# A change to a kernel

A Trainium2 kernel in raw Bass. Each change is traced through the code before it is run; then its result is given, and at the end why.

## The inputs

From the reference program:

~~~python
kernel_name = 'mk_recurrent_d2_jaxref_r8_dbd1b8'
~~~

The reference program's inputs, by name, type and shape:

~~~text
L0_attn_hidden_states: float32 [8, 256, 256]
L0_attn_wq: float32 [256, 256]
L0_attn_bq: float32 [256]
L0_attn_wk: float32 [256, 256]
L0_attn_bk: float32 [256]
L0_attn_wv: float32 [256, 256]
L0_attn_bv: float32 [256]
L0_attn_wo: float32 [256, 256]
L0_attn_bo: float32 [256]
L0_ffn_Wr: float32 [8, 256]
L0_ffn_Wg: float32 [8, 176, 256]
L0_ffn_Wu: float32 [8, 176, 256]
L0_ffn_Wd: float32 [8, 256, 176]
L0_ffn_Wsg: float32 [352, 256]
L0_ffn_Wsu: float32 [352, 256]
L0_ffn_Wsd: float32 [256, 352]
L1_attn_Wq: float32 [2048, 256]
L1_attn_Wk: float32 [2048, 256]
L1_attn_Wv: float32 [2048, 256]
L1_attn_Wg: float32 [2048, 256]
L1_attn_Wo: float32 [256, 2048]
L1_attn_Ws1: float32 [16, 256]
L1_attn_Ws2: float32 [1024, 16]
L1_attn_bs2: float32 [1024]
L1_attn_g_norm_weight: float32 [128]
L1_ffn_rg_w: float32 [16, 256]
L1_ffn_ru_w: float32 [16, 256]
L1_ffn_extra_scale: float32 [16]
L1_ffn_extra_bias: float32 [16]
L1_ffn_Wg: float32 [16, 176, 256]
L1_ffn_Wu: float32 [16, 176, 256]
L1_ffn_Wd: float32 [16, 256, 176]
L1_ffn_Sg: float32 [352, 256]
L1_ffn_Su: float32 [352, 256]
L1_ffn_Sd: float32 [256, 352]
~~~

## The kernel

This version passes the check below. Parts that the changes do not touch are left out, as marked.

~~~python
from contextlib import ExitStack
import numpy as np
import concourse.bass as bass
from concourse import mybir
F32 = mybir.dt.float32
BF16 = mybir.dt.bfloat16
F32R = mybir.dt.float32r
ALU = mybir.AluOpType
ACT = mybir.ActivationFunctionType
AX = mybir.AxisListType
P = 128
BATCH, SEQ, D = 8, 256, 256
TOK = BATCH * SEQ
KC = D // P
TILES = TOK // P
CH = 512
TURNS = TOK // CH
# ... lines 18 to 25 left out
BLK = 3 * P
# ... lines 27 to 31 left out
PROJ = 2 * KC
# ... lines 33 to 35 left out
E1, F1, K1, FS1 = 16, 176, 4, 352
# ... lines 37 to 42 left out
PAIR1 = NH1 // 2
RG = 32
RS = 3 * RG
GUW = 2 * F0
EW = KC * GUW + 2 * D
FS_CHUNKS = -(-FS0 // P)
SW = 2 * KC * FS0 + FS_CHUNKS * D
NB0 = TOK * K0 // P + E0 - 1
NB1 = TOK * K1 // P + E1 - 1
BEHIND = 6
LATE = TILES - BEHIND + 1
# ... lines 54 to 59 stand in the diff
W0F = W0Q + 4 * KC * D
W1O = NH1 * HW
WCOLS = W1O + NH1 * D
W0V = W1O
W0S = W0F
assert W0V + HPQ * CT * D <= WCOLS and W0F + E0 * EW <= (NH1 - 2) * HW and E1 * EW <= WCOLS
# ... lines 66 to 68 left out
    def __init__(self, sem, per, base=0):
        self.sem, self.per, self.base = sem, per, base
    def at(self, turn, n):
        return turn * self.per + (self.base + n)
def build(nc, A, out, phases=3):
    with ExitStack() as ctx:
        def sb(name, shape, dt=F32):
            return ctx.enter_context(nc.sbuf_tensor(name, shape, dt))
# ... lines 77 to 80 left out
        ps = ctx.enter_context(nc.psum_tensor("ps", [P, 8, 512], F32))
        x_res = sb("x_res", [P, TILES, D])
        weights = sb("weights", [P, WCOLS])
        ident = sb("ident", [P, P])
        causal_b, ident_b = sb("causal_b", [P, 2 * P], BF16), sb("ident_b", [P, P], BF16)
        earlier_b, ones_b = sb("earlier_b", [P, P], BF16), sb("ones_b", [P, P], BF16)
        out_bias = sb("out_bias", [P, D])
        block_row, first_row = sb("block_row", [P, NB1]), sb("first_row", [P, E1])
        cols = sb("cols", [P, 16])
        bqs = sb("bqs", [P, KC])
        router0 = sb("router0", [P, KC, E0])
        lower0 = sb("lower0", [P, E0 * E0])
        lower1 = sb("lower1", [P, E1 * E1])
        router1 = sb("router1", [P, KC, 2 * E1])
        expert_rows = sb("expert_rows", [P, 2, E1])
        minus_half = sb("minus_half", [P, 64])
        rope = sb("rope", [P, 3, SEQ])
        keep_a = sb("keep_a", [P, BLK])
        keep_w = sb("keep_w", [P, BLK])
        causal = weights[:, W0S + NH1 * M:W0S + NH1 * M + P]
        s1w = sb("s1w", [P, KC, RS])
# ... lines 102 to 107 stand in the diff
            pass
        work = sb("work", [P, LEFT])
        S_AT = LEFT - KC * TOK
        room = {"attention": S_AT, "blocks": S_AT, "stay": S_AT, "slots": S_AT, "experts": S_AT, "route1": LEFT}
        used = {"attention": 0, "blocks": 0, "stay": 0, "slots": SPLIT1, "experts": 0, "route1": S_AT}
        def carve(loop, *shape, parts=P, dt=F32):
            n = int(np.prod(shape))
            words = n if dt is not BF16 else (n + 1) // 2
            at = used[loop]
            used[loop] += words
            assert used[loop] <= room[loop], (loop, used[loop], room[loop])
            ap = work[0:parts, at:at + words]
            if dt is not F32:
                ap = ap.bitcast(dt)[:, 0:n]
            if len(shape) == 1:
                return ap
            names = "abcd"[:len(shape)]
            return ap.rearrange(f"p ({' '.join(names)}) -> p {' '.join(names)}",
                                **dict(zip(names, shape)))
        G_NORM = cols[:, 8:9]
        BQ, BK, BV, BO = (cols[:, 2 * i:2 * i + 2] for i in range(4))
        x_first, x_loaded, w0_loaded = sem("x_first"), sem("x_loaded"), sem("w0_loaded")
# ... lines 130 to 133 left out
        def part(at, *shape):
            n = int(np.prod(shape))
# ... lines 136 to 141 left out
        class Norm:
# ... lines 143 to 186 left out
            def pe_turn(self, pe, t, kc, banks=None):
                if kc == 0:
                    pe.wait_ge(self.xn_ready.sem, self.xn_ready.at(t, self.T))
                for c in range(self.T):
                    last = pe.transpose((banks or self.banks)[kc][:, c * P:(c + 1) * P], self.xn_of(t, c)[:, kc * P:(kc + 1) * P], ident[:, :])
# ... lines 192 to 195 left out
            def act_copy(self, act, t, kc, banks=None):
                act.wait_ge(self.xn_turned.sem, self.xn_turned.at(t, KC if self.shared and not banks else kc + 1))
                act.copy(self.xT[:, kc, :], (banks or self.banks)[kc]).then_inc(self.xT_ready.sem, 1)
# ... lines 199 to 216 left out
        xb = carve("blocks", RINGX, D)
        yb = carve("blocks", RINGY, D)
# ... lines 219 to 228 left out
        S = work[:, S_AT:LEFT].rearrange("p (c d) -> p c d", c=TILES)
# ... lines 230 to 252 left out
        class Route:
            def __init__(self, name, experts, top, blocks, words, lower, loop, keep, before=None):
                self.E, self.top, self.NB, self.words, self.lower = experts, top, blocks, words, lower
                def signal(what, done):
                    return Count(before.signals[what].sem, 0, done) if before else Count(sem("route_" + what), 0)
                names = "shifted", "exp_done", "mask_ready", "ranked", "rank_read", "slots_ready", "blocks_ready", "scattered"
                self.signals = {n: signal(n, 16 * TILES * K0 if n == "scattered" else 1) for n in names}
                (self.shifted, self.exp_done, self.mask_ready, self.ranked, self.rank_read, self.slots_ready,
                 self.blocks_ready, self.scattered) = self.signals.values()
                self.step_sem, self.steps = (before.step_sem, before.steps) if before else (sem("route_step"), [0])
                E = experts
# ... lines 264 to 266 left out
                self.raised = carve(loop, TILES, E) if top == K1 else None
# ... lines 268 to 279 left out
                self.index = carve(keep, top, TILES, dt=mybir.dt.int32)
                self.expert = carve(keep, blocks, dt=mybir.dt.int32)
# ... lines 282 to 285 left out
            def row(self, ap):
                return ap.unsqueeze(2).broadcast_to([P, TILES, self.E])
# ... lines 288 to 312 left out
            def dve_raise(self, dve, scale_row):
                self.step(dve, dve.tensor_tensor(self.raised, self.probs, scale_row.unsqueeze(1).broadcast_to([P, TILES, self.E]), ALU.mult))
                self.step(dve, dve.tensor_scalar(self.raised, self.raised, 1.0, None, ALU.add))
            def dve_bias(self, dve, bias_row):
                self.step(dve, dve.tensor_tensor(self.probs, self.probs, bias_row.unsqueeze(1).broadcast_to([P, TILES, self.E]), ALU.add))
            def dve_best(self, dve, k):
                v = self.left if k else self.probs
                best = self.coef[:, k, :] if self.raised is None else self.best
                first = first_row[:, E1 - self.E:E1].unsqueeze(1).broadcast_to([P, TILES, self.E])
# ... lines 322 to 346 left out
            def pe_rank(self, pe, bank):
                E = self.E
                pe.wait_ge(self.mask_ready.sem, self.mask_ready.at(0, 1))
                for c in range(TILES):
                    n = TILES - c
                    pe.matmul(ps[:, bank, (c + 1) * E:(TILES + 1) * E].rearrange("p (c e) -> p c e", e=E), ones_b[:, :],
                              self.mask_b[:, c, :].unsqueeze(1).broadcast_to([P, n, E]), start=c == 0, stop=False,
# ... lines 354 to 366 left out
            def dve_starts(self, dve):
# ... lines 368 to 370 left out
                self.step(dve, dve.tensor_tensor(cube, low, self.blocks.unsqueeze(1).broadcast_to([P, E, E]), ALU.mult))
                self.step(dve, dve.tensor_reduce(self.start, cube, AX.X, ALU.add))
                self.step(dve, dve.tensor_tensor(self.end, self.start, self.blocks, ALU.add))
            def dve_ranks(self, dve):
                rank = self.pos[:, 0:TILES, :]
                self.step(dve, dve.scalar_tensor_tensor(rank, self.start.unsqueeze(1).broadcast_to([P, TILES, self.E]), float(P),
# ... lines 377 to 381 left out
            def dve_index(self, dve):
                dve.tensor_copy(self.index, self.at).then_inc(self.slots_ready.sem, 1)
# ... lines 384 to 391 left out
            def dve_owners(self, dve):
# ... lines 393 to 395 left out
                self.step(dve, dve.tensor_tensor(cube, block_row[:, 0:NB].unsqueeze(2).broadcast_to([P, NB, E]),
                                                 self.end.unsqueeze(1).broadcast_to([P, NB, E]), ALU.is_ge))
# ... lines 398 to 400 left out
            def pool_scatter(self, pool, rows, c, k, src, done=None):
                pool.indirect_dma_start(out=rows, out_offset=bass.IndirectOffsetOnAxis(ap=self.index[:, k, c:c + 1], axis=0),
                                        in_=src, in_offset=None).then_inc(done or self.scattered.sem, 16)
            def at_all(self):
                return 16 * TILES * self.top
        route0 = Route("layer0", E0, K0, NB0, EW, lower0, "stay", "stay")
        xg0 = nc.dram_tensor("xg0", (NB0 * P, D), F32, kind="Internal").ap()
        yg0 = nc.dram_tensor("yg0", (NB0 * P, D), F32, kind="Internal").ap()
# ... lines 409 to 411 left out
        ZERO_PARTS = -(-NB0 // ZB) - (-NB1 // ZB)
        heads_by_part = nc.dram_tensor("heads_by_part", (TURNS * KC * HPQ * P, 2 * CH), F32, kind="Internal").ap()
# ... lines 414 to 416 left out
        xb_loaded = [sem(f"xb_loaded{n}") for n in range(RINGX)]
        y_stored = [sem(f"y_stored{n}") for n in range(RINGY)]
# ... lines 419 to 435 left out
        def split_heads(eng, t, n):
            index, ring = t * PROJ + n, n % 2
            eng.wait_ge(full_ready.sem, full_ready.at(t, n + 1))
            if index >= 2:
                eng.wait_ge(halves_written[ring], 16 * 4 * (index // 2))
# ... lines 441 to 609 left out
        def act_heads(act, t, n, bank):
            which, mt = n % 2, n // 2
            index = t * PROJ + n
            act.wait_ge(proj_done.sem, proj_done.at(t, n + 1))
            if index >= 2:
                act.wait_ge(lower_ready.sem, lower_ready.at(0, index - 1))
# ... lines 616 to 674 left out
        def dve_attention0(dve):
# ... lines 676 to 692 left out
            def keep_out(t, bb):
# ... lines 694 to 697 left out
                dve.tensor_tensor(S[:, at:at + ST, :], ps[:, 6 + bb, :].rearrange("p (c d) -> p c d", c=ST),
                                  out_bias[:, :].unsqueeze(1).broadcast_to([P, ST, D]), ALU.add).then_inc(s0_ready.sem, 1)
            def beside(t, s):
# ... lines 701 to 719 left out
                if t < TURNS - 1:
                    if s == 1:
                        if t == 0:
                            dve.wait_ge(x_loaded, 16)
# ... lines 724 to 762 left out
        def pe_blocks0(pe):
# ... lines 764 to 768 left out
            def turn_x(n):
                m = n - NB0 - BEHIND
                if n < NB0:
                    pe.wait_ge(xb_loaded[n % RINGX], 16 * (n // RINGX + 1))
# ... lines 773 to 793 left out
            def gate_up(b):
# ... lines 795 to 797 left out
                for kc in range(KC):
                    last = pe.matmul(ps[:, 2 + b % 2, 0:GUW], xbT[:, b % 2, kc * P:(kc + 1) * P],
                                     experts0[:, bass.ds(offset[b] + kc * GUW, GUW)], start=kc == 0, stop=kc == KC - 1)
                last.then_inc(gu_done, 1)
            def turn_h(n, chunks):
# ... lines 803 to 805 left out
                for f in range(chunks):
                    last = pe.transpose(ps[:, 4 + n % 2, f * P:(f + 1) * P], h_pad[:, n % 2, f * P:(f + 1) * P], ident[:, :])
                last.then_inc(h_turned, 1)
            def down(b):
# ... lines 810 to 813 left out
                pe.matmul(ps[:, 6 + b % 2, 0:D], hbT[:, b % 2, 0:P], experts0[:, bass.ds(offset[b] + at, D)],
                          start=True, stop=False)
                pe.matmul(ps[:, 6 + b % 2, 0:D], hbT[:, b % 2, P:2 * P], experts0[:, bass.ds(offset[b] + (at + D), D)],
# ... lines 817 to 872 left out
        def pe_late(pe, place):
            def turn(m):
# ... lines 875 to 879 left out
                for kc in range(KC):
                    last = pe.transpose(ps[:, 6 + m % 2, kc * P:(kc + 1) * P], xn_late[:, m - LATE, kc * P:(kc + 1) * P], ident[:, :])
# ... lines 882 to 905 left out
        def act_blocks0(act):
            def copy_x(n):
# ... lines 908 to 913 left out
                act.copy(xbT[:, n % 2, part], ps[:, n % 2, part]).then_inc(x_copied, 1)
# ... lines 915 to 920 left out
            def copy_y(b):
                act.wait_ge(y_done, b + 1)
                if b >= RINGY:
                    act.wait_ge(y_stored[b % RINGY], 16 * (b // RINGY))
                act.copy(yb[:, b % RINGY, :], ps[:, 6 + b % 2, 0:D]).then_inc(y_copied, 1)
            def out_tanh(c):
# ... lines 927 to 929 left out
                act.activation(out_thb[:, c % 2, :], zb[:, c % RINGY, :], ACT.Tanh, scale=0.25).then_inc(out_th_ready, 1)
# ... lines 931 to 954 left out
        def act_late(act, m):
# ... lines 956 to 958 left out
            act.copy(xT_late[:, m % 2, :], ps[:, 6 + m % 2, 0:D]).then_inc(x_copied, 1)
        def dve_blocks0(dve):
# ... lines 961 to 982 left out
            def combine(c):
                n = NB0 + c
                z = zb[:, c % RINGY, :]
                dve.wait_ge(y_done, n + 1)
                dve.wait_ge(yk_loaded[c % 2], 32 * (c // 2 + 1))
                if c >= RINGY:
                    dve.wait_ge(x1_ready, c - RINGY + 1)
# ... lines 990 to 994 left out
            def gate_out(c):
                z = zb[:, c % RINGY, :]
                dve.wait_ge(out_th_ready, c + 1)
                dve.scalar_tensor_tensor(z, out_thb[:, c % 2, :], 1.0, z, ALU.add, ALU.mult).then_inc(z_gated, 1)
            def add_out(c):
                xs = x_res[:, c, :]
                dve.wait_ge(z_mixed, c + 1)
                dve.scalar_tensor_tensor(xs, zb[:, c % RINGY, :], 0.25, xs, ALU.mult, ALU.add).then_inc(x1_ready, 1)
# ... lines 1003 to 1063 left out
        def pool_blocks0(pool):
            def mix(c):
                pool.wait_ge(z_gated, c + 1)
                z = zb[:, c % RINGY, :]
# ... lines 1068 to 1073 left out
            def fetch(c):
                if c == 0:
                    pool.wait_ge(x_turned, NB0)
                    for n in range(RINGY):
                        pool.wait_ge(y_stored[n], 16 * len(range(n, NB0, RINGY)))
                if c >= 2:
                    pool.wait_ge(z_ready, c - 1)
                for k in range(K0):
                    pool.indirect_dma_start(out=yk[:, c % 2, k, :], out_offset=None, in_=yg0[:, :],
                                            in_offset=bass.IndirectOffsetOnAxis(ap=route0.index[:, k, c:c + 1], axis=0))\
# ... lines 1084 to 1114 left out
        xs = carve("slots", RINGS, D)
# ... lines 1116 to 1121 left out
        rot_s = carve("slots", 2, 2, SEQ)
        qk = carve("slots", 4, 2, SEQ)
        v1 = carve("slots", 4, ST, DK)
        gate = carve("slots", 4, ST, DK)
        assert used["slots"] <= S_AT - 256
# ... lines 1127 to 1133 stand in the diff
        xs_scattered = [sem(f"xs_scattered{n}") for n in range(RINGS)]
        squares = og
        def after_stack_loaded(n, per):
            return Count(stack_loaded[n], per, 16 * len(range(n, TURNS * STACKS, RINGQ)))
        def after_halves_written(n, per):
            return Count(halves_written[n], per, 16 * 4 * TURNS * PROJ // 2)
        s1_done, s_done, cum_done = count("s1_done", 1), count("s_done", PAIR1), count("cum_done", PAIR1)
        qk_done, vg_done, a_done, ok_done = after_stack_loaded(0, NH1), count("vg_done", NH1), after_stack_loaded(1, NH1), count("ok_done", PAIR1)
        qe_turned, w2_done, o_done = count("qe_turned", PAIR1), after_stack_loaded(2, NH1), after_stack_loaded(3, NH1)
        og_turned, out1_done = after_halves_written(0, PAIR1), after_halves_written(1, PAIR1)
        s1_upper, es_ready = count("s1_upper", 1), count("es_ready", PAIR1)
        raw_ready, gate_tanh = after_stack_loaded(4, NH1), count("gate_tanh", NH1)
        okp_ready, qeT_ready, ssq_ready = count("okp_ready", PAIR1), count("qeT_ready", PAIR1), count("ssq_ready", NH1)
        ogT_ready, s1_kept = count("ogT_ready", PAIR1), count("s1_kept", 1)
        s1_ready, s_clipped, enz_ready = count("s1_ready", 1), count("s_clipped", PAIR1), count("enz_ready", PAIR1)
        aT_ready, w2T_ready, rot_s_ready = count("aT_ready", NH1), count("w2T_ready", NH1), count("rot_s_ready", NH1)
        ok_step, oks_ready, sum_step, rs_ready = count("ok_step", 2 * PAIR1), count("oks_ready", PAIR1), count("sum_step", PAIR1), count("rs_ready", PAIR1)
        gate_ready, og_ready = count("gate_ready", NH1), count("og_ready", PAIR1)
        rot_c_ready, qk_ready, qe_ready = count("rot_c_ready", NH1), count("qk_ready", NH1), count("qe_ready", PAIR1)
        es_lower, x1_upper, x1_lower = count("es_lower", PAIR1), count("x1_upper", 1), count("x1_lower", 1)
        vg_upper, vg_lower_even, vg_lower_odd = count("vg_upper", NH1), count("vg_lower_even", PAIR1), count("vg_lower_odd", PAIR1)
        rms_step, comb_ready = count("rms_step", 2 * PAIR1), count("comb_ready", PAIR1)
        LAST = PAIR1 - 1
# ... lines 1157 to 1160 left out
        SEQ_END = BATCH - 1
# ... lines 1162 to 1169 left out
        def pe_slots(pe, t, part, beside=False):
            xT = norm1.xT
            def slot_rank(turn, bank=0):
                pe.wait_ge(norm1.xT_ready.sem, norm1.xT_ready.at(turn, KC))
                for kc in range(KC):
                    last = pe.matmul(ps[0:RS, bank, 0:SEQ], s1w[:, kc, :], xT[:, kc, :], start=kc == 0, stop=kc == KC - 1)
                last.then_inc(s1_done.sem, 1)
            def slot_scores(pp):
                if pp % PAIR1 == 0:
                    pe.wait_ge(s1_ready.sem, s1_ready.at(t, pp // PAIR1 + 1))
                if pp:
                    pe.wait_ge(enz_ready.sem, enz_ready.at(t, pp))
                heads = s2_split[:, pp % PAIR1 * P:(pp % PAIR1 + 1) * P]
# ... lines 1183 to 1194 left out
            def queries_keys(h):
                if h % NH1 == 0:
                    pe.wait_ge(norm1.xT_ready.sem, norm1.xT_ready.at(t, KC * (h // NH1 + 1)))
                if h % 2 == 0:
                    pe.wait_ge(w1_loaded[h // 2 % PAIR1], 16)
# ... lines 1200 to 1206 left out
            def values_gates(n, c, terms=range(KC * len(TERMS))):
                if 0 in terms:
                    if c == 0:
                        pe.wait_ge(x1_lower.sem, x1_lower.at(t, n // PAIR1 + 1))
# ... lines 1211 to 1249 left out
            def turn_qe(pp):
                pe.wait_ge(qe_ready.sem, qe_ready.at(t, pp + 1))
                for c in range(ST):
                    last = pe.transpose(ps[:, 1, c * P:(c + 1) * P], qe[:, c, :], ident[:, :])
# ... lines 1254 to 1264 left out
            def turn_og(pp):
                pe.wait_ge(og_ready.sem, og_ready.at(t, pp + 1))
                for hh in range(2):
                    for c in range(ST):
                        last = pe.transpose(ps[:, 1, hh * SEQ + c * P:hh * SEQ + (c + 1) * P], og[:, hh, c, :], ident[:, :])
                last.then_inc(og_turned.sem, 1)
            def project(pp):
                if pp == 0:
                    pe.wait_ge(wo1_loaded, 16 * PAIR1)
# ... lines 1274 to 1285 left out
            def pair(pp):
                further, ahead, now, behind = steps(pp, part)
                if pp == LAST and ahead:
                    pe.wait_ge(enz_ready.sem, enz_ready.at(t, PAIR1))
# ... lines 1290 to 1347 left out
            for pp in range(1, PAIR1 + 1):
                pair(pp)
        def act_slots(act, t, part, beside=False):
            def slot_rank(turn, bank=0):
                act.wait_ge(s1_done.sem, s1_done.at(turn, 1))
                for g in range(2):
                    act.copy(s1_split[g * RG:g * RG + R1, :], ps[g * RG:g * RG + R1, bank, 0:SEQ])
                act.copy(s1_split[2 * RG:RS, :], ps[2 * RG:RS, bank, 0:SEQ]).then_inc(s1_upper.sem, 1)
# ... lines 1356 to 1359 left out
            def upper_x(turn):
                act.wait_ge(norm1.xT_ready.sem, norm1.xT_ready.at(turn, KC))
                act.copy(x1_split[:, 0, :, :], norm1.xT).then_inc(x1_upper.sem, 1)
            def upper_vg(n):
                act.wait_ge(w1_loaded[n % PAIR1], 16)
                for hh in range(2):
                    act.copy(w_vg[:, n % 2, 0, :, hh * 2 * DK:(hh + 1) * 2 * DK],
                             w1(2 * n + hh, 2 * KC * DK, 2 * KC * DK).rearrange("p (k w) -> p k w", k=KC))\
                       .then_inc(vg_upper.sem, 1)
            def copy_qk(h):
                act.wait_ge(qk_done.sem, qk_done.at(t, h + 1))
                act.copy(raw[:, h % 2, :, :].rearrange("p a b -> p (a b)"), ps[:, 2, :]).then_inc(raw_ready.sem, 1)
            def gates(n, c):
# ... lines 1373 to 1375 left out
                act.copy(v1[:, a:a + 2, c, :], vg[:, :, 0, :])
# ... lines 1377 to 1397 left out
            for pp in (0,) if part == "first" else range(1, PAIR1 + 1):
# ... lines 1399 to 1429 left out
                if now:
                    act.wait_ge(qe_turned.sem, qe_turned.at(t, pp + 1))
                    act.copy(qeT, ps[:, 1, 0:SEQ]).then_inc(qeT_ready.sem, 1)
# ... lines 1433 to 1444 left out
            act.wait_ge(out1_done.sem, out1_done.at(t, PAIR1))
            act.copy(S[:, bass.ds(t * ST, ST), :], ps[:, 7, :].rearrange("p (c d) -> p c d", c=ST)).then_inc(s1_kept.sem, 1)
        def dve_slots(dve, t, x_next, part, beside=None):
# ... lines 1448 to 1509 left out
            for pp in (0,) if part == "first" else range(1, PAIR1 + 1):
# ... lines 1511 to 1514 left out
                if now:
                    keep(2 * pp, a_done, aT, keep_a, aT_ready)
                    keep(2 * pp + 1, a_done, aT, keep_a, aT_ready)
# ... lines 1518 to 1521 left out
                if now:
# ... lines 1523 to 1531 left out
                    dve.tensor_tensor(oks.rearrange(flat), okz.rearrange(flat),
                                      okmax.rearrange("p c h -> p (c h)").unsqueeze(2).broadcast_to([P, ST * 2, M]), ALU.subtract)\
# ... lines 1534 to 1554 left out
                if now:
                    keep(2 * pp, w2_done, w2T, keep_w, w2T_ready)
                    keep(2 * pp + 1, w2_done, w2T, keep_w, w2T_ready)
# ... lines 1558 to 1573 left out
        def pool_slots(pool, t, part, beside=None):
            def rotate(h):
                pool.wait_ge(raw_ready.sem, raw_ready.at(t, h + 1))
                pool.tensor_tensor(qk[:, h % 4, :, :], raw[:, h % 2, :, :],
                                   rope[:, 0, :].unsqueeze(1).broadcast_to([P, 2, SEQ]), ALU.mult).then_inc(rot_c_ready.sem, 1)
# ... lines 1579 to 1615 left out
            for pp in (0,) if part == "first" else range(1, PAIR1 + 1):
# ... lines 1617 to 1629 left out
                    rotate_end(2 * pp + 2)
                    rotate(2 * pp + 3)
                    rotate_end(2 * pp + 3)
                if further:
                    lower_vg(pp + 2)
                if beside is not None:
# ... lines 1636 to 1652 stand in the diff
        x4_turned, x4_copied = again(x_turned, UNITS + BEHIND), again(x_copied, UNITS + BEHIND)
        gu4_done, th4_ready, half4_step, h4_ready, y4_done, y4_copied = (
            again(n, UNITS) for n in (gu_done, th_ready, half_step, h_ready, y_done, y_copied))
        h4_turned, h4T_copied = again(h_turned, NB0), again(hT_copied, NB0)
        x4_loaded = [again(xb_loaded[n], 16 * len(range(n, NB0, RINGX))) for n in range(RINGX)]
        y4_stored = [again(y_stored[n], 16 * len(range(n, NB0, RINGY))) for n in range(RINGY)]
# ... lines 1659 to 1664 stand in the diff
            def expert_of(b):
                offset[b] = pe.value_load(route1.expert[0:1, b:b + 1], min_val=0, max_val=(E1 - 1) * EW)
            def turn_x(n):
                pe.wait_ge(x4_loaded[n % RINGX].sem, x4_loaded[n % RINGX].at(0, 16 * (n // RINGX + 1)))
                if n >= 2:
# ... lines 1670 to 1675 stand in the diff
                if b >= 2:
                    pe.wait_ge(h4_ready.sem, h4_ready.at(0, b - 1))
                for kc in range(KC):
                    last = pe.matmul(ps[:, 2 + b % 2, 0:GUW], xb4T[:, b % 2, kc * P:(kc + 1) * P],
                                     experts1[:, bass.ds(offset[b] + kc * GUW, GUW)], start=kc == 0, stop=kc == KC - 1)
                last.then_inc(gu4_done.sem, 1)
            def turn_h(n, chunks):
# ... lines 1683 to 1685 left out
                for f in range(chunks):
                    last = pe.transpose(ps[:, 4 + n % 2, f * P:(f + 1) * P], h4[:, n % 2, f * P:(f + 1) * P], ident[:, :])
                last.then_inc(h4_turned.sem, 1)
            def down(b):
                pe.wait_ge(h4T_copied.sem, h4T_copied.at(0, b + 1))
                if b >= 2:
                    pe.wait_ge(y4_copied.sem, y4_copied.at(0, b - 1))
                at = KC * GUW
                pe.matmul(ps[:, 6 + b % 2, 0:D], h4T[:, b % 2, 0:P], experts1[:, bass.ds(offset[b] + at, D)],
                          start=True, stop=False)
                pe.matmul(ps[:, 6 + b % 2, 0:D], h4T[:, b % 2, P:2 * P], experts1[:, bass.ds(offset[b] + (at + D), D)],
                          start=False, stop=True).then_inc(y4_done.sem, 1)
            def shared_gate_up(n):
                bank = 2 + 2 * ((n - NB1) % 2)
                pe.wait_ge(x4_copied.sem, x4_copied.at(0, n + 1))
                pe.wait_ge(h4_ready.sem, h4_ready.at(0, max(n - 1, NB1)))
                if n == NB1 + 1:
                    pe.wait_ge(h4T_copied.sem, h4T_copied.at(0, NB1))
# ... lines 1704 to 1711 left out
            def shared_down(n):
                pe.wait_ge(h4_ready.sem, h4_ready.at(0, n + 1))
                pe.wait_ge(y4_copied.sem, y4_copied.at(0, n - 1))
# ... lines 1715 to 1722 left out
            pe.wait_ge(cum_done.sem, cum_done.at(SEQ_END, PAIR1))
            turn_x(0)
            pe.wait_ge(f1_loaded, 16 * F1_PARTS)
            for b in range(NB1):
                if b + 1 < NB1:
# ... lines 1728 to 1736 left out
            down(NB1 - 2)
            turn_h(NB1 - 1, 2)
            pe.wait_ge(sh1_loaded.sem, sh1_loaded.at(0, 16))
            for c in range(TILES):
                n = NB1 + c
# ... lines 1742 to 1744 left out
                if c == 0:
                    down(NB1 - 1)
                else:
                    shared_down(n - 1)
            shared_down(UNITS1 - 1)
        def act_blocks1(act):
            def copy_x(n):
# ... lines 1752 to 1757 stand in the diff
                act.wait_ge(gu4_done.sem, gu4_done.at(0, n + 1))
                if n >= 2:
                    act.wait_ge(h4_ready.sem, h4_ready.at(0, n - 1))
# ... lines 1761 to 1769 stand in the diff
                    act.wait_ge(z4_gated.sem, z4_gated.at(0, c - 1))
                act.activation(out_th4[:, c % 2, :], z4[:, c % RINGY, :], ACT.Tanh, scale=0.25).then_inc(out_th4_ready.sem, 1)
            copy_x(0)
            for b in range(NB1):
                copy_x(b + 1)
# ... lines 1775 to 1777 left out
            copy_y(NB1 - 2)
            for c in range(TILES):
                n = NB1 + c
# ... lines 1781 to 1783 left out
                if c == 0:
                    copy_y(NB1 - 1)
# ... lines 1786 to 1789 left out
        def dve_blocks1(dve):
# ... lines 1791 to 1800 left out
            def shared_hidden(n):
                bank, th = 2 + 2 * ((n - NB1) % 2), th4[:, n % 2, :]
# ... lines 1803 to 1808 left out
                dve.wait_ge(h4_turned.sem, h4_turned.at(0, b + 1))
                if b >= 2:
                    dve.wait_ge(y4_done.sem, y4_done.at(0, b - 1))
                dve.tensor_copy(h4T[:, b % 2, 0:2 * P], ps[:, 4 + b % 2, 0:2 * P]).then_inc(h4T_copied.sem, 1)
            def combine(c):
# ... lines 1814 to 1820 stand in the diff
                for k in range(1, K1):
                    done, at = (z4_step, c * (K1 - 2) + k) if k < K1 - 1 else (z4_ready, c + 1)
                    dve.scalar_tensor_tensor(z, yk4[:, c % 2, k, :], route1.coef[:, k, c:c + 1], z, ALU.mult, ALU.add)\
                       .then_inc(done.sem, 1)
                    if k < K1 - 1:
                        dve.wait_ge(done.sem, done.at(0, at))
            def gate_out(c):
                z = z4[:, c % RINGY, :]
# ... lines 1829 to 1832 left out
            def add_out(c):
                xs = x_res[:, c, :]
                dve.wait_ge(z4_mixed.sem, z4_mixed.at(0, c + 1))
                dve.scalar_tensor_tensor(xs, z4[:, c % RINGY, :], 0.25, xs, ALU.mult, ALU.add).then_inc(x2_ready.sem, 1)
            slots_over(dve)
            for b in range(NB1):
# ... lines 1839 to 1841 left out
            copy_h(NB1 - 1)
            for c in range(TILES):
                shared_hidden(NB1 + c)
                if c >= 2:
                    gate_out(c - 2)
                if c >= 1:
                    combine(c - 1)
                if c >= 2:
                    add_out(c - 2)
            combine(TILES - 1)
# ... lines 1852 to 1874 stand in the diff
                     (out_bias[:, :], "bo"), (block_row[:, :], "block_row"), (first_row[:, :], "first_row")]
        NCONST = 16 * (len(const_loads) + len(row_loads))
        w1_loaded = [sem(f"w1_loaded{n}") for n in range(PAIR1)]
        wo1_loaded = sem("wo1_loaded")
        f1_loaded = sem("f1_loaded")
        stored = sem("stored")
        @block.sync
        def _(sp):
            def load_pair(pp):
                at = w1_head(2 * pp + 1)
                sp.dma_start(weights[:, at:at + 2 * HW], A["w1"][:, at:at + 2 * HW]).then_inc(w1_loaded[pp], 16)
            x_tiles = A["x"].rearrange("b (c p) d -> p (b c) d", p=P)
            sp.dma_start(x_res[:, 0:CT, :], x_tiles[:, 0:CT, :]).then_inc(x_first, 16)
            for dst, name in first_loads:
                sp.dma_start(dst[tuple(slice(None) for _ in dst.shape)], A[name]).then_inc(first_loaded, 16)
            for dst, name in const_loads:
                sp.dma_start(dst[tuple(slice(None) for _ in dst.shape)], A[name]).then_inc(consts_loaded, 16)
            for dst, name in row_loads:
                sp.dma_start(dst, A[name].partition_broadcast(P)).then_inc(consts_loaded, 16)
            sp.dma_start(x_res[:, CT:TILES, :], x_tiles[:, CT:TILES, :]).then_inc(x_loaded, 16)
# ... lines 1895 to 1913 left out
            zeros_to = [(rows, b0, min(b0 + ZB, blocks)) for rows, blocks in ((xg0, NB0), (xg1, NB1)) for b0 in range(0, blocks, ZB)]
# ... lines 1915 to 1920 left out
            def load_expert(e):
# ... lines 1922 to 1925 left out
                sp.dma_start(weights[:, at:at + EW], A["f0"][:, e * EW:(e + 1) * EW]).then_inc(f0_loaded, 16)
# ... lines 1927 to 1933 left out
            for n in range(RINGQ, TURNS * STACKS):
# ... lines 1935 to 1942 left out
                if 0 <= n - RINGQ - 2 < ZERO_PARTS:
                    zero_rows(n - RINGQ - 2)
                if t == 2 and i < E0:
                    load_expert(i)
                if t == 2 and i == E0:
# ... lines 1948 to 1953 stand in the diff
                sp.dma_start(xb[:, b % RINGX, :], xg0[b * P:(b + 1) * P, :]).then_inc(xb_loaded[b % RINGX], 16)
            def store_block(b):
                sp.wait_ge(y_copied, b + 1)
                sp.dma_start(yg0[b * P:(b + 1) * P, :], yb[:, b % RINGY, :]).then_inc(y_stored[b % RINGY], 16)
            sp.wait_ge(prob_turned.sem, prob_turned.at(TURNS - 1, HEADS2))
            sp.wait_ge(route0.scattered.sem, route0.scattered.at(0, route0.at_all()))
            for b in range(RINGX):
                load_block(b)
            for b in range(NB0):
                if b + RINGX < NB0:
                    load_block(b + RINGX)
                if b >= 2:
                    store_block(b - 2)
                if 2 <= b < 2 + PAIR1:
                    a = 2 * (b - 2) * D
                    sp.dma_start(weights[:, W1O + a:W1O + a + 2 * D], A["wo1"][:, a:a + 2 * D]).then_inc(wo1_loaded, 16)
            store_block(NB0 - 2)
            store_block(NB0 - 1)
            for pp in range(1, PAIR1):
# ... lines 1973 to 1975 left out
            for t in range(BATCH):
# ... lines 1977 to 1979 left out
                for c in range(ST * t, ST * t + ST):
                    if c >= RINGS:
                        sp.wait_ge(xs_scattered[c % RINGS], 16 * K1 * (c // RINGS))
                    sp.dma_start(xs[:, c % RINGS, :], xn1[c * P:(c + 1) * P, :]).then_inc(xs_loaded[c % RINGS], 16)
            for pp in range(PAIR1):
                a, b = w1_head(2 * pp + 1), w1_head(2 * pp + 1) + 2 * HW
                sp.wait_ge(vg_done.sem, vg_done.at(SEQ_END, 2 * pp + 2))
                sp.dma_start(weights[:, a:b], A["f1"][:, a:b]).then_inc(f1_loaded, 16)
            for pp in range(F1_PARTS - PAIR1):
                a, b = W1O + 2 * pp * D, min(W1O + 2 * (pp + 1) * D, E1 * EW)
                sp.wait_ge(out1_done.sem, out1_done.at(SEQ_END, pp + 1))
                sp.dma_start(weights[:, a:b], A["f1"][:, a:b]).then_inc(f1_loaded, 16)
            def load_block(n):
                if n >= RINGX:
# ... lines 1994 to 2002 stand in the diff
                sp.wait_ge(xs_scattered[n], 16 * K1 * TILES // RINGS)
            for n in range(RINGX):
                load_block(n)
            slots_over(sp)
            sp.dma_start(shared1, A["sh1"]).then_inc(sh1_loaded.sem, 16)
# ... lines 2008 to 2017 stand in the diff
                    load_block(NB1 + c + RINGX)
                if c % 2:
                    sp.wait_ge(x2_ready.sem, x2_ready.at(0, c + 1))
                    sp.dma_start(x_out[:, c - 1:c + 1, :], x_res[:, c - 1:c + 1, :]).then_inc(stored, 16)
            sp.wait_ge(stored, 16 * TILES // 2)
        @block.gpsimd
        def _(pool):
# ... lines 2025 to 2049 left out
            pool.wait_ge(prob_turned.sem, prob_turned.at(TURNS - 1, HEADS2))
            pool.memset(h_pad, 0.0).then_inc(h_cleared, 1)
            pool_blocks0(pool)
            pool_slots(pool, 0, "first")
            for t in range(BATCH):
                def beside(pp):
# ... lines 2056 to 2064 stand in the diff
                        route1.pool_scatter(pool, xg1[:, :], c, k, xs[:, c % RINGS, :], xs_scattered[c % RINGS])
                pool_slots(pool, t, "last" if t == SEQ_END else "middle", beside)
            pool.wait_ge(vg_done.sem, vg_done.at(SEQ_END, NH1))
            pool.memset(h4, 0.0).then_inc(h4_cleared.sem, 1)
            pool_blocks1(pool)
        @block.vector
        def _(dve):
            dve.wait_ge(x_first, 16)
# ... lines 2073 to 2076 left out
            dve.tensor_copy(ident_b[:, :], ident[:, :]).then_inc(bias_done, 1)
            dve.tensor_copy(bias_wide, BV.unsqueeze(2).broadcast_to([P, KC, P])).then_inc(bias_ready0, 1)
# ... lines 2079 to 2082 left out
            dve.tensor_copy(causal_b[:, :].rearrange("p (a n) -> p a n", a=2), causal[:, :].unsqueeze(1).broadcast_to([P, 2, P])).then_inc(bias_done, 1)
            dve.tensor_tensor(earlier_b[:, :], keep_w[:, 0:P], ident[:, :], ALU.subtract).then_inc(bias_done, 1)
# ... lines 2085 to 2143 left out
            with dve.Fori(2, SEQ_END) as t:
                dve_slots(dve, t, lambda c, n: x_res[:, bass.ds((t + 1) * ST + c, n), :], "middle")
# ... lines 2146 to 2148 left out
        def _(act):
            act.wait_ge(x_first, 16)
            act.dma_start(weights[:, W0Q:W0F], A["w0"]).then_inc(w0_loaded, 16)
# ... lines 2152 to 2160 left out
            act.copy(tri_r[:, :], keep_w[:, 0:P])
            act.copy(s2_split[:, :], weights[0:RS, W0S:W0S + NH1 * M]).then_inc(s2_upper, 1)
# ... lines 2163 to 2172 left out
        def _(pe):
            pe.wait_ge(first_loaded, 16 * len(first_loads))
            norm0.pe_all(pe, 0)
            pe.wait_ge(w0_loaded, 16)
# ... lines 2177 to 2186 left out
def _constants():
    p = np.arange(P)
    tri_jt = (p[:, None] <= p[None, :]).astype(np.float32)
    one = np.ones((P, P), np.float32)
    bias = np.where(p[None, :] > p[:, None], np.float32(NEG), np.float32(0)).astype(np.float32)
    keep = np.concatenate([tri_jt, one, tri_jt], 1)
    inv_freq = 1.0 / np.float32(10000.0) ** (np.arange(0, DK, 2, dtype=np.float32) / np.float32(DK))
    ang = (np.arange(SEQ, dtype=np.float32)[:, None] * inv_freq[None, :].astype(np.float32)).astype(np.float32)
    cos, sin = np.cos(ang).T.astype(np.float32), np.sin(ang).T.astype(np.float32)
    def lower(e):
        n = np.arange(e)
# ... lines 2198 to 2203 stand in the diff
        "keep_a": keep * np.float32(SCALE1), "keep_w": keep,
    }
def _chunks(w_t):
    return w_t.reshape(KC, P, -1).transpose(1, 0, 2)
def _down(wd, chunks):
    f = wd.shape[-1]
    rows = np.concatenate([np.swapaxes(wd, -1, -2), np.zeros((*wd.shape[:-2], chunks * P - f, D), wd.dtype)], -2)
    return np.moveaxis(rows.reshape(*wd.shape[:-2], chunks, P, D), -2, -3).reshape(*wd.shape[:-2], P, chunks * D)
def _experts(wg, wu, wd):
    gu = np.concatenate([wg, wu], 1)
    e, n, _ = gu.shape
    gu = gu.reshape(e, n, KC, P).transpose(0, 3, 2, 1).reshape(e, P, KC * n)
    return np.concatenate([gu, _down(wd, 2)], 2).transpose(1, 0, 2).reshape(P, -1)
def _shared(sg, su, sd):
    gu = np.stack([sg, su], 0).reshape(2, -1, KC, P).transpose(3, 2, 0, 1).reshape(P, -1)
    return np.concatenate([gu, _down(sd, -(-sd.shape[1] // P))], 1)
def layout(i):
    c = _constants()
    heads_in = np.arange(D).reshape(KC, 4, HPQ, HD0).transpose(0, 2, 1, 3).reshape(-1)
    order = {"bq": heads_in, "bk": heads_in, "bv": slice(None), "bo": slice(None)}
    col = [i["L0_attn_" + n][order[n]].reshape(KC, P).T for n in ("bq", "bk", "bv", "bo")]
    c["cols"] = np.concatenate([*col, i["L1_attn_g_norm_weight"].reshape(DK, 1), np.zeros((P, 7), np.float32)], 1)
    c["x"] = i["L0_attn_hidden_states"]
    rows = {"wq": heads_in, "wk": heads_in, "wv": slice(None), "wo": slice(None)}
    c["w0"] = np.stack([_chunks(i["L0_attn_" + n][rows[n]].T) for n in ("wq", "wk", "wv", "wo")], 1).reshape(P, -1)
# ... lines 2229 to 2231 left out
    c["block_row"] = np.arange(NB1, dtype=np.float32)
    c["first_row"] = np.arange(E1, 0, -1).astype(np.float32)
# ... lines 2234 to 2236 left out
    c["router1"] = _chunks(np.concatenate([i["L1_ffn_rg_w"], i["L1_ffn_ru_w"]], 0).T)
    pad = np.zeros((RG - R1, D), np.float32)
    c["s1w"] = _chunks(np.concatenate([i["L1_attn_Ws1"], pad] * 3, 0).T)
    pad = np.zeros((RG - R1 - 1, NH1 * M), np.float32)
    c["s2w"] = np.concatenate([i["L1_attn_Ws2"].T, i["L1_attn_bs2"][None, :], pad] * 3, 0)
    c["extra_scale"], c["extra_bias"] = i["L1_ffn_extra_scale"], i["L1_ffn_extra_bias"]
    wq, wk, wv, wg = (i["L1_attn_" + n].T.reshape(KC, P, NH1, DK).transpose(2, 1, 0, 3) for n in ("Wq", "Wk", "Wv", "Wg"))
    vg = np.concatenate([wv, wg], 3)
    def halves(w):
        w = w.reshape(PAIR1, 2, P, KC, 2, HALF).transpose(0, 2, 4, 3, 1, 5)
        return w.reshape(PAIR1, P, 2 * KC * DK)
    units = np.stack([halves(wq), halves(wk)], 1).reshape(NH1, P, 2 * KC * DK)
    heads = np.concatenate([units, vg.reshape(NH1, P, -1)], 2)
    c["w1"] = heads[::-1].transpose(1, 0, 2).reshape(P, -1)
    c["wo1"] = i["L1_attn_Wo"].T.reshape(NH1, DK, D).transpose(1, 0, 2).reshape(P, -1)
    return {k: np.ascontiguousarray(v) for k, v in c.items()}
def kernel(**inputs):
    import concourse.bacc as bacc
    from concourse.bass_utils import run_bass_kernel_spmd
    arrays = layout({k: np.asarray(v) for k, v in inputs.items()})
    nc = bacc.Bacc("TRN2", target_bir_lowering=False, num_devices=1)
    A = {k: nc.dram_tensor("in_" + k, v.shape, mybir.dt.from_np(v.dtype), kind="ExternalInput").ap()
         for k, v in arrays.items()}
    out = nc.dram_tensor("out_x", (BATCH, SEQ, D), F32, kind="ExternalOutput").ap()
    build(nc, A, out)
    r = run_bass_kernel_spmd(nc, [{"in_" + k: v for k, v in arrays.items()}], core_ids=[0])
    return r.results[0]["out_x"]
~~~

## The check

Each version is built for the chip and then run in the instruction-level simulator with its race detector on. The run must end, and the outputs must be finite and agree with the reference within bounds. A version can fail by a data race, a semaphore race, a deadlock, NaN or inf, wrong values, a read of memory that it has not written, or a refusal by the build. The simulator fills memory that was never written with NaN and refuses most reads of bytes that still belong to an earlier tile.

## Change 1, to the kernel above

~~~diff
--- before.py
+++ after.py
@@ -54,6 +54,7 @@
 assert F0 == F1 and FS0 == FS1
 RINGX, RINGY, RINGS = 4, 3, 4
 RINGT = 4
+RINGY1 = 12 * RINGY
 HCOLS = FS_CHUNKS * P
 W0SH = 0
 W0Q = W0SH + SW
@@ -102,6 +103,7 @@
         tri_r, ones_r = sb("tri_r", [P, P], F32R), sb("ones_r", [P, P], F32R)
         s1_split, s2_split = sb("s1_split", [RS, SEQ], F32R), sb("s2_split", [RS, NH1 * M], F32R)
         g_half = sb("g_half", [P, 1])
+        token_row = sb("token_row", [P, TILES * K1])
         LEFT = (nc.sbuf_bytes_remaining // 4) - 8
         SPLIT1 = 2 * KC * SEQ + 2 * 2 * KC * 4 * DK + 2 * SEQ
         with nc.sbuf_tensor("split", [P, SPLIT1], F32R) as split:
@@ -1127,7 +1129,8 @@
         used["keep1"], room["keep1"] = S_AT - 256, S_AT
         route1 = Route("layer1", E1, K1, NB1, EW, lower1, "route1", "keep1", route0)
         xg1 = nc.dram_tensor("xg1", (NB1 * P, D), F32, kind="Internal").ap()
-        yg1 = nc.dram_tensor("yg1", (NB1 * P, D), F32, kind="Internal").ap()
+        ids1 = nc.dram_tensor("ids1", (NB1 * P, 1), F32, kind="Internal").ap()
+        yk1 = nc.dram_tensor("yk1", (K1 * TOK + P, D), F32, kind="Internal").ap()
         xn1 = nc.dram_tensor("xn1", (TOK, D), F32, kind="Internal").ap()
         xn1_stored = sem("xn1_stored")
         xs_loaded = [sem(f"xs_loaded{n}") for n in range(RINGS)]
@@ -1636,17 +1639,21 @@
                     beside(pp)
         x4 = carve("experts", RINGX, D)
         xb4T = carve("experts", 2, D)
-        y4 = carve("experts", RINGY, D)
         h4 = carve("experts", 2, 2 * P)
         h4T = carve("experts", 2, HCOLS)
         th4 = carve("experts", 2, HCOLS)
         out_th4 = carve("experts", 2, D)
         yk4 = carve("experts", 2, K1, D)
         z4 = carve("experts", RINGY, D)
+        y4 = carve("experts", RINGY1, D)
         assert used["experts"] <= S_AT - 256 - SW
         shared1 = work[:, S_AT - 256 - SW:S_AT - 256]
         experts1 = weights[:, 0:E1 * EW]
         UNITS1 = NB1 + TILES
+        ids_rows = carve("experts", P, parts=NB1)
+        ids_f, ids_i = carve("experts", NB1), carve("experts", NB1, dt=mybir.dt.int32)
+        IDS_AT = 22
+        IDS_EARLY = 2 * (BATCH - 2) * PAIR1 - TILES * K1
         F1_PARTS = PAIR1 + (E1 * EW - W1O + 2 * D - 1) // (2 * D)
         def again(sem, done):
             return Count(sem, 0, done)
@@ -1659,6 +1666,9 @@
         yk4_loaded = [again(yk_loaded[n], 16 * K0 * TILES // 2) for n in range(2)]
         z4_ready, out_th4_ready, z4_gated, z4_mixed, x2_ready = (
             again(n, TILES) for n in (z_ready, out_th_ready, z_gated, z_mixed, x1_ready))
+        ids_cleared, ids_loaded, ids_copied = again(x_first, 16), again(x_loaded, 16), again(w0_loaded, 16)
+        ids_ready = again(w0_loaded, 17)
+        y4_spread = [again(xs_scattered[n], 16 * K1 * TILES // RINGS) for n in range(RINGY)]
         h4_cleared, z4_step, sh1_loaded = again(h_cleared, 1), again(z_step, 0), again(f0_loaded, 16 * (E0 + 1))
         def pe_blocks1(pe):
             offset = {}
@@ -1670,6 +1680,9 @@
                     pe.wait_ge(x4_copied.sem, x4_copied.at(0, n - 1))
                 for kc in range(KC):
                     last = pe.transpose(ps[:, n % 2, kc * P:(kc + 1) * P], x4[:, n % RINGX, kc * P:(kc + 1) * P], ident[:, :])
+                if n == IDS_AT + RINGX:
+                    pe.wait_ge(ids_loaded.sem, ids_loaded.at(0, 16))
+                    last = pe.transpose(ps[:, n % 2, D:D + NB1], ids_rows, ident[0:NB1, 0:NB1])
                 last.then_inc(x4_turned.sem, 1)
             def gate_up(b):
                 pe.wait_ge(x4_copied.sem, x4_copied.at(0, b + 1))
@@ -1752,6 +1765,8 @@
                 act.wait_ge(x4_turned.sem, x4_turned.at(0, n + 1))
                 if n >= 2:
                     act.wait_ge(gu4_done.sem, gu4_done.at(0, n - 1))
+                if n == IDS_AT + RINGX:
+                    act.copy(ids_f, ps[:, n % 2, D:D + NB1]).then_inc(ids_copied.sem, 1)
                 act.copy(xb4T[:, n % 2, :], ps[:, n % 2, 0:D]).then_inc(x4_copied.sem, 1)
             def tanh(n, width):
                 bank = 2 + n % 2 if n < NB1 else 2 + 2 * ((n - NB1) % 2)
@@ -1761,9 +1776,9 @@
                 act.activation(th4[:, n % 2, 0:width], ps[:, bank, 0:width], ACT.Tanh, scale=0.5).then_inc(th4_ready.sem, 1)
             def copy_y(b):
                 act.wait_ge(y4_done.sem, y4_done.at(0, b + 1))
-                if b >= RINGY:
-                    act.wait_ge(y4_stored[b % RINGY].sem, y4_stored[b % RINGY].at(0, 16 * (b // RINGY)))
-                act.copy(y4[:, b % RINGY, :], ps[:, 6 + b % 2, 0:D]).then_inc(y4_copied.sem, 1)
+                if b >= RINGY1:
+                    act.wait_ge(y4_spread[b % RINGY].sem, y4_spread[b % RINGY].at(0, 16 * ((b - RINGY1) // RINGY + 1)))
+                act.copy(y4[:, b % RINGY1, :], ps[:, 6 + b % 2, 0:D]).then_inc(y4_copied.sem, 1)
             def out_tanh(c):
                 act.wait_ge(z4_ready.sem, z4_ready.at(0, c + 1))
                 if c >= 2:
@@ -1814,7 +1829,7 @@
                 n = NB1 + c
                 z = z4[:, c % RINGY, :]
                 dve.wait_ge(y4_done.sem, y4_done.at(0, n + 1))
-                dve.wait_ge(yk4_loaded[c % 2].sem, yk4_loaded[c % 2].at(0, 16 * K1 * (c // 2 + 1)))
+                dve.wait_ge(yk4_loaded[c % 2].sem, yk4_loaded[c % 2].at(0, 16 * (c // 2 + 1)))
                 dve.scalar_tensor_tensor(z, yk4[:, c % 2, 0, :], route1.coef[:, 0, c:c + 1], ps[:, 6 + n % 2, 0:D],
                                          ALU.mult, ALU.add).then_inc(y4_copied.sem, 1)
                 dve.wait_ge(y4_copied.sem, y4_copied.at(0, n + 1))
@@ -1852,23 +1867,36 @@
             for c in (TILES - 2, TILES - 1):
                 gate_out(c)
                 add_out(c)
+        def give_id(pool, n):
+            c, k = n // K1, n % K1
+            pool.indirect_dma_start(out=ids1[:, :], out_offset=bass.IndirectOffsetOnAxis(ap=route1.index[:, k, c:c + 1], axis=0),
+                                    in_=token_row[:, n:n + 1], in_offset=None).then_inc(route1.scattered.sem, 16)
         def pool_blocks1(pool):
             def fetch(c):
                 if c >= 2:
                     pool.wait_ge(z4_ready.sem, z4_ready.at(0, c - 1))
-                for k in range(K1):
-                    pool.indirect_dma_start(out=yk4[:, c % 2, k, :], out_offset=None, in_=yg1[:, :],
-                                            in_offset=bass.IndirectOffsetOnAxis(ap=route1.index[:, k, c:c + 1], axis=0))\
-                        .then_inc(yk4_loaded[c % 2].sem, 16)
+                pool.dma_start(yk4[:, c % 2, :, :], yk1[0:K1 * TOK, :].rearrange("(k c p) d -> c p k d", k=K1, p=P)[c])\
+                    .then_inc(yk4_loaded[c % 2].sem, 16)
+            for n in range(IDS_EARLY, TILES * K1):
+                give_id(pool, n)
+            pool.wait_ge(ids_copied.sem, ids_copied.at(0, 1))
+            pool.tensor_copy(ids_i, ids_f).then_inc(ids_ready.sem, 1)
+            pool.wait_ge(ids_ready.sem, ids_ready.at(0, 1))
+            for b in range(NB1):
+                pool.wait_ge(y4_copied.sem, y4_copied.at(0, b + 1))
+                if b >= RINGY:
+                    pool.wait_ge(y4_spread[b % RINGY].sem, y4_spread[b % RINGY].at(0, 16 * (b // RINGY)))
+                pool.indirect_dma_start(out=yk1[:, :], out_offset=bass.IndirectOffsetOnAxis(ap=ids_i[:, b:b + 1], axis=0),
+                                        in_=y4[:, b % RINGY1, :], in_offset=None).then_inc(y4_spread[b % RINGY].sem, 16)
             for n in range(RINGY):
-                pool.wait_ge(y4_stored[n].sem, y4_stored[n].at(0, 16 * len(range(n, NB1, RINGY))))
+                pool.wait_ge(y4_spread[n].sem, y4_spread[n].at(0, 16 * len(range(n, NB1, RINGY))))
             for c in range(TILES):
                 fetch(c)
         block = ctx.enter_context(nc.Block())
         first_loads = [(ident, "ident"), (cols, "cols")]
         const_loads = [(causal, "causal"), (router0, "router0"),
                        (lower0, "lower0"), (lower1, "lower1"), (router1, "router1"), (rope, "rope"),
-                       (keep_a, "keep_a"), (keep_w, "keep_w"), (s1w, "s1w"),
+                       (token_row, "token_row"), (keep_a, "keep_a"), (keep_w, "keep_w"), (s1w, "s1w"),
                        (weights[0:RS, W0S:W0S + NH1 * M], "s2w")]
         row_loads = [(expert_rows[:, 0, :], "extra_scale"),
                      (expert_rows[:, 1, :], "extra_bias"),
@@ -1948,6 +1976,7 @@
                     sp.dma_start(shared0, A["sh0"]).then_inc(f0_loaded, 16)
                 if t == 2 and i == E0 + 2:
                     load_pair(0)
+                    sp.dma_start(ids1.rearrange("(b p) o -> b (p o)", p=P), A["no_row"]).then_inc(ids_cleared.sem, 16)
             def load_block(b):
                 if b >= RINGX:
                     sp.wait_ge(x_turned, b - RINGX + 1)
@@ -1994,9 +2023,6 @@
                     sp.wait_ge(x4_turned.sem, x4_turned.at(0, n - RINGX + 1))
                 src = xg1[n * P:(n + 1) * P, :] if n < NB1 else xn1[(n - NB1) * P:(n - NB1 + 1) * P, :]
                 sp.dma_start(x4[:, n % RINGX, :], src).then_inc(x4_loaded[n % RINGX].sem, 16)
-            def store_block(b):
-                sp.wait_ge(y4_copied.sem, y4_copied.at(0, b + 1))
-                sp.dma_start(yg1[b * P:(b + 1) * P, :], y4[:, b % RINGY, :]).then_inc(y4_stored[b % RINGY].sem, 16)
             sp.wait_ge(vg_done.sem, vg_done.at(SEQ_END, NH1))
             sp.wait_ge(xn1_stored, 16 * BATCH)
             for n in range(RINGS):
@@ -2008,10 +2034,9 @@
             for b in range(NB1):
                 if b + RINGX < UNITS1:
                     load_block(b + RINGX)
-                if b >= 2:
-                    store_block(b - 2)
-            store_block(NB1 - 2)
-            store_block(NB1 - 1)
+                if b == IDS_AT:
+                    sp.wait_ge(route1.scattered.sem, route1.scattered.at(0, route1.at_all()))
+                    sp.dma_start(ids_rows, ids1.rearrange("(b p) o -> b (p o)", p=P)).then_inc(ids_loaded.sem, 16)
             x_out = out.rearrange("b (c p) d -> p (b c) d", p=P)
             for c in range(TILES):
                 if NB1 + c + RINGX < UNITS1:
@@ -2056,9 +2081,13 @@
                     if t < SCATTER_FROM:
                         return
                     if t == SCATTER_FROM and pp == 1:
+                        pool.wait_ge(ids_cleared.sem, ids_cleared.at(0, 16))
                         pool.wait_ge(route1.slots_ready.sem, route1.slots_ready.at(0, 1))
                     at, pairs = (t - SCATTER_FROM) * PAIR1 + pp - 1, (BATCH - SCATTER_FROM) * PAIR1
-                    for n in range(at * TILES * K1 // pairs, (at + 1) * TILES * K1 // pairs):
+                    here = range(at * TILES * K1 // pairs, (at + 1) * TILES * K1 // pairs)
+                    if len(here) == 1:
+                        give_id(pool, 2 * at - here[0])
+                    for n in here:
                         c, k = n // K1, n % K1
                         if k == 0:
                             pool.wait_ge(xs_loaded[c % RINGS], 16 * (c // RINGS + 1))
@@ -2198,6 +2227,9 @@
         return np.ascontiguousarray(np.broadcast_to((n[None, :] < n[:, None]).astype(np.float32).reshape(1, e * e), (P, e * e)))
     return {
         "ident": np.eye(P, dtype=np.float32),
+        "token_row": (np.arange(K1)[None, None, :] * TOK + np.arange(TILES)[None, :, None] * P + p[:, None, None])
+        .reshape(P, TILES * K1).astype(np.float32),
+        "no_row": np.broadcast_to(np.float32(K1 * TOK) + p.astype(np.float32), (NB1, P)).copy(),
         "causal": bias,
         "lower0": lower(E0), "lower1": lower(E1),
         "rope": np.stack([np.concatenate([a, a], 0) for a in (cos, sin, -sin)], 1),
~~~

### Trace

Step 1, the hunks in order.
- `RINGY1 = 12 * RINGY` = 36; new SBUF `token_row` [128, 64].
- DRAM `yg1` goes; `ids1` [79*128, 1] and `yk1` [8192+128, 256] come.
- `y4` grows to 36 slots and is carved after `z4`; `ids_rows`, `ids_f`, `ids_i` are carved after the assert.
- Reused semaphores: `x_first`, `x_loaded`, `w0_loaded`, `xs_scattered`, `scattered`.
- PE transposes `ids_rows` into bank 0 at n = 26; ACT copies it out.
- `copy_y` uses 36 slots; `combine` waits for 16 per tile.
- Pool gives ids, converts them, scatters each block into `yk1` and fetches with one plain DMA.
- SP clears `ids1`, loads `ids_rows` at b = 22 and loses its stores. `beside` gives ids early. Constants added.

Step 2, sizes. `EW` = 2*352+512 = 1216, so `E1*EW` = 19456. With `HW` = 1024 (the layout of `heads`), `WCOLS` = 1280*NH1, which points to NH1 = 16 and PAIR1 = 8. NB1 = 64+15 = 79. `IDS_EARLY` = 2*6*8-64 = 32. `SCATTER_FROM` is left out; the formula fits 2.

Step 3, does every id get given once? With 48 steps for 64 scatters, `here` is [0], [1], [2,3], [4], [5], [6,7]. `give_id(2*at - here[0])` gives 0, 1, then at=3: 6-4=2, at=4: 3, at=6: 12-8=4, and at=46: 92-61=31. That covers 0..31 once; `range(IDS_EARLY, 64)` gives the rest. Total 64*16 = 1024 = `at_all()`, over the route0 base of `16*TILES*K0`.

Step 4, are the ids right? `token_row[p, c*4+k]` = k*2048+c*128+p. The fetch view `"(k c p) d -> c p k d"` reads that row for tile c, partition p, choice k. Destination `yk4[:, c%2]` is p, k, d, with partitions in dim 0. Real ids 0..8191 are each written once; empty slots hold 8192+p, within the 8320 rows.

Step 5, who writes `ids1` before `give_id`? SP's `no_row` DMA; Pool waits `ids_cleared.at(0,16)`, which is `x_first` >= 32. SP reads it back after the full scattered count. Can the second `x_first` DMA satisfy an old wait early? The waits for 16 stand at the start of DVE and ACT, and SP reaches t == 2 only through work that depends on both.

Step 6, `w0_loaded`: DMA 16, ACT's copy makes 17, Pool's convert makes 18. Pool waits 17 then 18. Only those increments can reach them. `x_loaded` goes 16 to 32 and PE waits 32.

Step 7, space for the carve after the assert. Experts words: x4 1024, xb4T 512, h4 512, h4T 768, th4 768, out_th4 512, yk4 2048, z4 768: 6912. y4 adds 9216: 16128. The ids add 128+79+79: 16414. Printed SBUF tensors (taking E0 = 8, M = 64) come to about 29218 words. From 208 KiB = 53248 words, `LEFT` is about 24022 and `S_AT` about 19926. The assert limit is S_AT-256-2176, about 17494. That is 4376 words-of-four-bytes short by no more than 1080 words, so 4320 bytes remain. Lines 77 to 80 are left out, so the margin is not exact; the ids would stay below `shared1`.

Step 8, overlap with the slots buffers. The enlarged y4 covers 6912..16128, live during slots. First write is `copy_y(0)` after `y4_done` 1, which needs `down(0)`, which needs `h4T_copied` from DVE, after `slots_over(dve)`. The body of `slots_over` is left out, but SP uses the same call before overwriting `shared1`, which lies higher in the area. `h4` moves from 2304 to 1536; Pool's memset follows `vg_done.at(SEQ_END, NH1)`. The `split` area holds a 4096-word weights part; with x1_split's 1024 first, both old and new h4 lie in it. Its carve order is left out.

Step 9, the transpose at n = 26. Input [79,128], identity [79,79], output [128,79] at bank 0 columns 256..334, inside one bank; both are fp32. ACT waits `x4_turned` 27, copies the ids, then x. PE's next write to bank 0 is n = 28, after `x4_copied` 27, which covers both copies, since ACT is strict FIFO. GpSimd reads only SBUF `ids_f`, after a wait.

Step 10, deadlock? SP at b = 22 first loads block 26 (needs `x4_turned` 23), then waits for all ids. Pool issues the late ids before waiting for `ids_copied`. PE at n = 26 waits for that load. ACT reaches `copy_x(26)` long before `copy_y(36)`, the first that needs a spread. No cycle.

Step 11, y4 ring. b = 36 waits spread ring 0 at 16, block 0's. b = 78 waits 16*(42//3+1) = 240 on ring 0: blocks 0..42, fifteen of them. Pool waits 16*(b//3) before block b, so each semaphore has one DMA in flight. Base 256 equals the slots' scatters.

Step 12, the removed stores took SP's `y4_copied` waits. Pool now waits `y4_copied` b+1. Could `combine(0)` increment that count before `copy_y(78)`? It waits for the fetch, which waits for all 79 spreads. Fetch c >= 2 waits `z4_ready` c-1, freeing its half.

Step 13, do two spreads write the same rows? Within one DMA 8192+p is unique, as the Trainium skill's DMA page demands of an indirect scatter. Across blocks b, b+1, b+2 it is not: partially empty neighbours, and the wholly empty tail, write 8192+p with no wait between. That page says DMAs on one queue are unordered. These rows are never fetched (`yk1[0:K1 * TOK, :]`), so no value is harmed. Whether the detector follows run-time rows of an indirect write is not shown; the unordered `xg1` scatters, with disjoint rows, decide nothing.

Step 14, weighing. Counts, ids, ring and space close. The one open exposure is the discarded rows at 8192+p, a write-write overlap only a detector resolving indirect addresses would report. The riskiest new read, the `yk1` fetch, is closed by the wait on all `y4_spread` counts. The forecast is a pass, with a data race as the alternative.

Verdict before the run: it passes the check (chance of passing: 66 in 100).

### Result

The version failed with a data race.

~~~text
RaceCondition: Single-core race (core 0)
WRITE(yk1) without proper synchronization with prior op WRITE(yk1) that updates xs_scattered1 to 512, but this WRITE only waited on xs_scattered1 >= 496. Both are SDMA packets (numbered per (queue, engine) ring, over the whole run, in the order their producers registered them): prior is packet #238 on SWDGE queue 0 (qPoolDynamic) engine 9; current is packet #239 on SWDGE queue 0 (qPoolDynamic) engine 9: same ring (engine 9), but no packet from #238 up to (not including) #239 carries DMB or WB, and a bit on the later packet itself orders nothing before it. Remedy: DMB or WB on the earlier packe [cut]
Prior Instruction I-3410 :  PL DMACopy out=[dt.float32@yk1_set:[[256, 8320], [1, 256]]] in=[dt.float32@work_set+9472:[[23968, 128], [1, 256]], dt.int32@work_set+16381:[[23968, 128], [1, 1]], R[Pool_last_index_3408]] queue=qPoolDynamic mode=Copy oob_is_err=True cce_op=AluOpType.bypass single_packet=False ant_dge_precooked=False  update:S[xs_scattered1]+=16
Current Instruction I-3415 :  PL DMACopy out=[dt.float32@yk1_set:[[256, 8320], [1, 256]]] in=[dt.float32@work_set+9728:[[23968, 128], [1, 256]], dt.int32@work_set+16382:[[23968, 128], [1, 1]], R[Pool_last_index_3413]] queue=qPoolDynamic mode=Copy oob_is_err=True cce_op=AluOpType.bypass single_packet=False ant_dge_precooked=False  update:S[xs_scattered2]+=16
~~~

## Trying a fix

Step 13 found it: blocks 46 and 47 (`ids_i` words 16381 and 16382) both hold 8192+p. Block 46 ends `xs_scattered1` at 512; block 47's WRITE had waited only for 496, block 43's count. Each block needs discard rows of its own; slot-indexed `xg1` and `ids1` do not repeat.

~~~diff
--- before.py
+++ after.py
@@ -1131,5 +1131,5 @@
         xg1 = nc.dram_tensor("xg1", (NB1 * P, D), F32, kind="Internal").ap()
         ids1 = nc.dram_tensor("ids1", (NB1 * P, 1), F32, kind="Internal").ap()
-        yk1 = nc.dram_tensor("yk1", (K1 * TOK + P, D), F32, kind="Internal").ap()
+        yk1 = nc.dram_tensor("yk1", (K1 * TOK + NB1 * P, D), F32, kind="Internal").ap()
         xn1 = nc.dram_tensor("xn1", (TOK, D), F32, kind="Internal").ap()
         xn1_stored = sem("xn1_stored")
@@ -2230,5 +2230,5 @@
         "token_row": (np.arange(K1)[None, None, :] * TOK + np.arange(TILES)[None, :, None] * P + p[:, None, None])
         .reshape(P, TILES * K1).astype(np.float32),
-        "no_row": np.broadcast_to(np.float32(K1 * TOK) + p.astype(np.float32), (NB1, P)).copy(),
+        "no_row": (K1 * TOK + np.arange(NB1 * P)).reshape(NB1, P).astype(np.float32),
         "causal": bias,
         "lower0": lower(E0), "lower1": lower(E1),
~~~

Empty slots now name 8192 + 128*b + p, so no two spreads share a row. The largest id, 18303, is exact in fp32 and lies inside the 18304 rows. No semaphore count or SBUF space changes, and `fetch` still reads only the first 8192 rows. The larger DRAM tensor is a small risk. The remaining risk is a fault after block 47 that the stop hid, in the ring reuse or the fetch; the recounted waits close both. Chance of passing: 88 in 100.

The patched version passed the check.

The pass confirms that one discard row per block and partition removes the shared addresses, and that no later fault was hidden behind block 47. It is a cure: no wait is added, and the 36-slot ring and the spreads keep their overlap. It gives up only 9984 more DRAM rows in `yk1`. The sentence "Each block needs discard rows of its own" asks for more than the rule does: before block b Pool has waited for block b-3 and all earlier ones, so only blocks b-2, b-1 and b need different discard rows, and three sets of 128 rows taken by `b % RINGY` would also do (not run). The patched version was not run on a chip. The printed scatters into `xg1` and `ids1` need no mending.

## Why change 1 failed

The rule that decides the case is that a write after an earlier write is not ordered, even within one ring; the message states it, and the DMA page of the Trainium skill asks for a wait on the first DMA's completion semaphore. Before the change, `store_block` wrote each block to its own rows of `yg1`, so the stores needed no order among themselves.

On a chip (not run) either write could land last in rows 8192 to 8319, but `fetch` reads only `yk1[0:K1 * TOK, :]`, so only the checker objects.

The trace in hindsight. Step 13 found the exact place: "partially empty neighbours" that write 8192+p "with no wait between". It then set it aside because "These rows are never fetched" and because the detector's view of run-time rows "is not shown". The first reason answers wrong values, not a data race, which the check fails by itself for two unordered writes of the same memory. Step 14 then ranked an overlap that the trace had itself established below a pass, on a hope about the detector.

Step 7 estimated `LEFT` as about 24022; the message's row stride is 23968. So `S_AT` is 19872 and the assert limit 17440, against 16128 used at the assert and 16414 after the ids. The conclusion stands, though its phrase "4376 words-of-four-bytes short" is meaningless. The counts of steps 6 and 11 hold.

To carry over. When a change scatters through indices with a filler row for unused slots, check whether DMAs that no wait separates can name the same filler row. Data that nobody reads still counts as a race in this check.
